# Cross-attention block with rotary embeddings and an NF4-quantized gated feed-forward layer

A Trainium2 kernel in Tile, and a series of changes to it. Each change is traced through the code, then its result is given.

The kernel projects keys, values and the first queries, runs 64 attention steps (8 key heads, 8 batch rows, 4 query heads per step), then a gated feed-forward layer. Each fp32 operand of a projection is split into a high and a low float32r part by `split`, and `product` adds three matmuls per pair in one PSUM bank. NF4 quantization of the feed-forward weights is a generator, `quantize`, that `pump` advances in credits between the other work, while `store` and `end_store` write its results. Staging buffers, PSUM banks and the `qr` tiles are slots shared by tag, and each tile takes its slot at its first write. Semaphores follow from the tile reads and writes in program order, so the order in which closures such as those in `later`, `todo` and `plan` are called decides what each read sees.

## The inputs

The reference program's inputs, by name, type and shape:

~~~text
x: float32 [8, 128, 512]
ctx_4096: float32 [8, 128, 512]
mask_1x1xSxS2_bk0: bool [1, 1, 128, 128]
L0_xattn_Wq: float32 [512, 4096]
L0_xattn_Wk: float32 [512, 1024]
L0_xattn_Wv: float32 [512, 1024]
L0_xattn_Wo: float32 [4096, 512]
L0_ffn_w1: float32 [1376, 512]
L0_ffn_w2: float32 [1376, 512]
L0_ffn_w3: float32 [512, 1376]
~~~

## The kernel

This version passes the check below.

~~~python
import math
from contextlib import ExitStack
import numpy as np
import concourse.bass as bass
import concourse.tile as tile
from concourse import mybir
from concourse.masks import make_identity
from concourse._compat import with_exitstack
F32 = mybir.dt.float32
F32R = mybir.dt.float32r
BF16 = mybir.dt.bfloat16
I32 = mybir.dt.int32
U8 = mybir.dt.uint8
AF = mybir.ActivationFunctionType
ALU = mybir.AluOpType
AX = mybir.AxisListType
P = 128
B, T, D = 8, 128, 512
NH, NKV, HD = 32, 8, 128
G = NH // NKV
H = 1376
KT = D // P
NHT = (H + P - 1) // P
EPS = 1e-5
ATTN_MULT = 0.08838834764831845
CAP = 30.0
BLK = 64
NG = 44
NF4 = np.array(
    [-1.0, -0.6961928009986877, -0.5250730514526367, -0.39491748809814453,
     -0.28444138169288635, -0.18477343022823334, -0.09105003625154495, 0.0,
     0.07958029955625534, 0.16093020141124725, 0.24611230194568634,
     0.33791524171829224, 0.44070982933044434, 0.5626170039176941,
     0.7229568362236023, 1.0], dtype=np.float32)
BOUNDS = (NF4[:-1] + NF4[1:]) * np.float32(0.5)
BIG = 2.0 ** 100
NEG = [i for i in range(15) if NF4[i] < 0]
POS = [i for i in range(15) if NF4[i + 1] > 0]
def tables():
    e = np.arange(0, HD, 2, dtype=np.float32)
    inv = (np.float32(1.0) / np.float32(10000.0) ** (e / np.float32(HD))).astype(np.float32)
    phase = np.arange(T, dtype=np.float32)[:, None] * inv[None, :]
    phase = np.tile(phase, (1, 2)).T
    cos, sin = np.cos(phase).astype(np.float32), np.sin(phase).astype(np.float32)
    sgn = sin.copy()
    sgn[:HD // 2] *= -1
    bias = np.array([np.nextafter(BOUNDS[i], np.float32(np.inf)) if i in NEG else -BOUNDS[i]
                     for i in range(15)] + [0], dtype=np.float32) * np.float32(BIG)
    return (np.ascontiguousarray(np.stack([cos, sgn], axis=1)),
            np.ascontiguousarray(np.broadcast_to(bias, (P, 16))))
@with_exitstack
def block_kernel(ctx: ExitStack, tc: tile.TileContext, x, ctxt, mask, wq, wk, wv, wo, w1, w2, w3, w12t, w3_t,
                 rope_tab, nf_bias, out):
    nc = tc.nc
    V, S, Q, E = nc.vector, nc.scalar, nc.gpsimd, nc.tensor
    cp = ctx.enter_context(tc.tile_pool(name="const", bufs=1))
    dram = ctx.enter_context(tc.tile_pool(name="dram", bufs=1, space=bass.MemoryType.DRAM))
    ps = ctx.enter_context(tc.tile_pool(name="ps", bufs=2, space=bass.MemoryType.PSUM))
    tp = ctx.enter_context(tc.tile_pool(name="tp", bufs=2))
    nf = ctx.enter_context(tc.tile_pool(name="nf", bufs=2))
    xp = ctx.enter_context(tc.tile_pool(name="xp", bufs=2))
    ctx.enter_context(tc.manual_schedule())
    def bank(tag, name):
        shape = [P, 1024 if tag == "pv" else 512]
        return ps.tile(shape, F32, tag=tag, name=name, bufs=2 if tag == "q" else 1)[:, :512]
    w12t_d = dram.tile([NHT, 2, P, 2, KT, P], F32, name="w12t_d")
    kr_d = dram.tile([NKV, 2, P, 512], F32, name="kr_d")
    v_d = dram.tile([NKV, P, B, HD], F32, name="v_d")
    scale_d = dram.tile([2, 2, 8, NHT * P], F32, name="scale_d")
    scale3_d = dram.tile([2, NG + 2, 4, P], F32, name="scale3_d")
    ident = cp.tile([P, P], F32, name="ident")
    make_identity(nc, ident)
    warm = bank("pv", "warm")
    for k in range(16):
        E.transpose(warm[:, k % 4 * P:(k % 4 + 1) * P], ident, ident)
    tab = cp.tile([P, 2, T], F32, name="tab")
    bias = cp.tile([P, 16], F32, name="bias")
    acc = [cp.tile([P, D], F32, name=f"acc{b}") for b in range(B)]
    def rsqrt(v, y, n, name, E=V):
        i = tp.tile([P, n], I32, tag="rs_i", name=f"i_{name}")
        t = tp.tile([P, n], F32, tag="rs_t", name=f"t_{name}")
        V.tensor_single_scalar(i, v.bitcast(I32), 1, op=ALU.logical_shift_right)
        V.tensor_scalar(y.bitcast(I32), i, -1.0, float(0x5F3759DF), ALU.mult, ALU.add)
        for _ in range(3):
            E.tensor_tensor(t, y, y, ALU.mult)
            if E is V:
                E.scalar_tensor_tensor(t, t, -0.5, v, ALU.mult, ALU.mult)
                E.scalar_tensor_tensor(y, t, 1.5, y, ALU.add, ALU.mult)
            else:
                E.tensor_tensor(t, t, v, ALU.mult)
                E.tensor_scalar(t, t, -0.5, 1.5, ALU.mult, ALU.add)
                E.tensor_tensor(y, y, t, ALU.mult)
    def rsqrt_apart(v, y, n, name):
        p = ps.tile([P, 1024], F32, tag="c", name=f"rp_{name}", bufs=1)
        i, r = p[:, :n].bitcast(I32), p[:, 512:512 + n]
        t = tp.tile([P, n], F32, tag="rs_t", name=f"t_{name}")
        V.tensor_single_scalar(i, v.bitcast(I32), 1, op=ALU.logical_shift_right)
        V.tensor_scalar(r.bitcast(I32), i, -1.0, float(0x5F3759DF), ALU.mult, ALU.add)
        for k in range(3):
            V.tensor_tensor(t, v, r, ALU.mult)
            V.scalar_tensor_tensor(t, t, -0.5, r, ALU.mult, ALU.mult)
            V.scalar_tensor_tensor(y if k == 2 else r, t, 1.5, r, ALU.add, ALU.mult)
    class LayerNorm:
        def __init__(self, bs, name):
            self.bs, self.name = list(bs), name
            self.mv = tp.tile([P, len(self.bs), 2], F32, tag="ln_mv", name=f"mv_{name}")
        def sums(self, b):
            st = tp.tile([P, 6], F32, tag="ln_st", name=f"st_{self.name}_{b}")
            V.bn_stats(st, acc[b])
            V.bn_aggr(self.mv[:, self.bs.index(b)], st)
        def finish(self, engine=V, apart=False):
            n = len(self.bs)
            self.y = tp.tile([P, n], F32, tag="ln_y", name=f"y_{self.name}")
            v = tp.tile([P, n], F32, tag="ln_v", name=f"v_{self.name}")
            if apart:
                S.activation(v, self.mv[:, :, 1], AF.Copy, bias=EPS)
                rsqrt_apart(v, self.y, n, self.name)
                return
            V.tensor_single_scalar(v, self.mv[:, :, 1], EPS, op=ALU.add)
            rsqrt(v, self.y, n, self.name, engine)
        def rows(self, b, tag="xn"):
            i = self.bs.index(b)
            xn = tp.tile([P, D], F32, tag=tag, name=f"xn_{self.name}_{b}")
            V.tensor_scalar(xn, acc[b], self.mv[:, i, 0:1], self.y[:, i:i + 1], ALU.subtract, ALU.mult)
            return xn
    def split(hi, lo, src, engine):
        S.copy(hi, src)
        engine.tensor_tensor(lo, src, hi, ALU.subtract)
    def transposed(hi, lo, src, name, tag):
        pt = bank(tag, f"pt_{name}")
        for k in range(KT):
            E.transpose(pt[:, k * P:(k + 1) * P], src[:, k * P:(k + 1) * P], ident)
        return lambda: split(hi, lo, pt.rearrange("p (k t) -> p k t", k=KT), V)
    def product(out, pairs, start=True, stop=True, high=False):
        n = len(pairs)
        for i, ((ah, al), (bh, bl)) in enumerate(pairs):
            three = [(ah, bh), (al, bh), (ah, bl)] if high else [(ah, bl), (ah, bh), (al, bh)]
            for j, (a, b) in enumerate(three):
                E.matmul(out, a, b, start=start and i + j == 0, stop=stop and i == n - 1 and j == 2)
    def scales(a, r, w):
        V.tensor_reduce(a, blocks(w), AX.X, ALU.max, apply_absolute_value=True)
        Q.tensor_single_scalar(r, a, 2.0 ** -126, op=ALU.max)
        return lambda: V.reciprocal(r, r)
    def blocks(ap):
        return ap.rearrange("p (b k) -> p b k", k=BLK)
    class Unit:
        p = P
        def tile(self, tag, name, dtype=F32, bufs=2):
            return nf.tile([P, 1024], dtype, tag=tag, name=f"{name}_{self.name}", bufs=bufs)[:self.p, :self.n]
        def bound(self, i):
            m = self.tile("nf_m", f"nm_{i}", BF16, 3)
            up = i in POS
            S.activation(m, self.w, AF.Relu, bias=bias[:self.p, i:i + 1], scale=BIG if up else -BIG)
            step = float(NF4[i + 1] - NF4[i])
            if i == NEG[-1]:
                self.c = ps.tile([P, 1024], F32, tag="c", name=f"nc_{self.name}", bufs=1)[:self.p, :self.n]
                V.tensor_single_scalar(self.c, m, step, op=ALU.min)
            else:
                V.scalar_tensor_tensor(self.c, m, step, self.c, ALU.min,
                                       ALU.subtract if i == POS[0] else ALU.add)
        def normalize(self):
            Q.tensor_tensor(self.w, self.w, self.s, ALU.mult)
        def begin(self):
            self.s = self.scale(0)
    class Down(Unit):
        def __init__(self, h0, h1):
            self.name, self.tiles = f"w3_{h0}", range(h0 // P, (h1 + P - 1) // P)
            self.p, self.n = min(P, h1 - h0), len(self.tiles) * D
        def part(self, t, h):
            i = h - self.tiles[0]
            return t[:, i * D:(i + 1) * D]
        def scale(self, t):
            s = self.tile("nf_s", f"s{t}")
            for h in self.tiles:
                g = 1 + h * P // 32
                src = scale3_d[t, g:g + self.p // 32].rearrange("g e p -> g (e p)")
                for j in range(self.p // 32):
                    nc.sync.dma_start(self.part(s, h)[j * 32:(j + 1) * 32], src[j:j + 1].to_broadcast([32, D]))
            return s
        def load(self):
            self.w = self.tile("nf_w", "w")
            for h in self.tiles:
                nc.sync.dma_start(self.part(self.w, h), w3_t[h * P:h * P + self.p])
            self.s = self.scale(1)
        def finish(self):
            V.tensor_tensor(self.w, self.c, self.s, ALU.mult)
            for h in self.tiles:
                fresh.append(lambda tag, h=h: self.store(h))
        def store(self, h):
            pool, tag, bufs = (f1, "w3t", 8) if h < 8 else (nf, "nf_t", 2) if h < 10 else (xp, "wide", 2)
            t = w3t[h] = pool.tile([P, 2, KT, P], F32R, tag=tag, name=f"w3t_{h}", bufs=bufs)
            own = t.rearrange("p i k c -> p i (k c)")[:self.p].rearrange("p i (c e) -> p i e c", e=4)
            split(own[:, 0], own[:, 1], self.part(self.w, h).rearrange("p (e c) -> p e c", e=4), Q)
    class Up(Unit):
        def __init__(self, js, start, r):
            self.name, self.js, self.start, self.r = f"w12_{js[0]}_{start}", js, start, r
            self.n = len(js) * KT * r
        def parts(self, t):
            n = KT * self.r
            return [(j, t[:, i * n:(i + 1) * n].rearrange("p (k h) -> p k h", k=KT)) for i, j in enumerate(self.js)]
        def scale(self, t):
            s = self.tile("nf_s", f"s{t}")
            for j, part in self.parts(s):
                for half in range(2):
                    src = scale_d[t, j, half::2, self.start:self.start + self.r]
                    nc.sync.dma_start(part[half * BLK:(half + 1) * BLK],
                                      src.unsqueeze(0).to_broadcast([BLK, KT, self.r]))
            return s
        def load(self):
            self.w = self.tile("nf_w", "w")
            n = min(H - self.start, self.r)
            if n < self.r:
                Q.memset(self.w, 0.0)
            for j, part in self.parts(self.w):
                nc.sync.dma_start(part[:, :, :n],
                                  w12t[j].rearrange("k p h -> p k h")[:, :, self.start:self.start + n])
            self.s = self.scale(1)
        def finish(self):
            V.tensor_tensor(self.w, self.c, self.s, ALU.mult)
            for j, part in self.parts(self.w):
                for i in range(self.r // P):
                    fresh.append(lambda tag, h=self.start // P + i, j=j, src=part[:, :, i * P:(i + 1) * P]:
                                 self.store(h, j, src))
        def store(self, h, j, src):
            t = nf.tile([P, 2, KT, P], F32R, tag="nf_t", name=f"dqt_{h}_{j}")
            split(t[:, 0], t[:, 1], src, Q)
            nc.sync.dma_start(w12t_d[h, j], t.bitcast(F32))
    class Scales:
        def __init__(self, h):
            self.h = h
        def load(self):
            self.w = nf.tile([P, 2 * D], F32, tag="nf_t", name=f"ws_{self.h}")
            rows = slice(self.h * P, min(H, self.h * P + P))
            n = rows.stop - rows.start
            if n < P:
                Q.memset(self.w, 0.0)
            for j, w in enumerate((w1, w2)):
                nc.sync.dma_start(self.w[:n, j * D:(j + 1) * D], w[rows])
        def find(self):
            self.s = nf.tile([P, 2, 16], F32, tag="nf_ar", name=f"ar_{self.h}")
            last = scales(self.s[:, 0], self.s[:, 1], self.w)
            def later():
                last()
                fresh.append(self.turn)
            return later
        def turn(self, tag):
            pt = bank(tag, f"pt_ar_{self.h}")[:2 * 16, :P]
            E.transpose(pt, self.s.rearrange("p t b -> p (t b)"), ident)
            def later():
                t = nf.tile([2 * 16, P], F32, tag="nf_st", name=f"art_{self.h}", bufs=1)
                S.copy(t, pt)
                nc.sync.dma_start(scale_d.rearrange("t j b h -> (t j b) h")[:, self.h * P:(self.h + 1) * P], t)
            stored.append(later)
    class Scales3:
        nb = 4 * H // BLK
        s = cp.tile([P, 2, nb], F32, name="ar3")
        def __init__(self, u):
            self.u, self.cols = u, slice(u * 1024, min(4 * H, u * 1024 + 1024))
        def load(self):
            self.w = nf.tile([P, 2 * D], F32, tag="nf_t", name=f"ws3_{self.u}")[:, :self.cols.stop - self.cols.start]
            nc.sync.dma_start(self.w, w3.rearrange("(p e) h -> p (e h)", e=4)[:, self.cols])
        def find(self):
            own = slice(self.cols.start // BLK, self.cols.stop // BLK)
            last = scales(self.s[:, 0, own], self.s[:, 1, own], self.w)
            def later():
                last()
                if self.cols.stop == 4 * H:
                    fresh.append(self.turn)
            return later
        def turn(self, tag):
            pt = bank(tag, "pt_ar3").rearrange("b (t p) -> b t p", p=P)[:self.nb, :2]
            for t in range(2):
                E.transpose(pt[:, t], self.s[:, t], ident)
            def later():
                art = nf.tile([self.nb, 2, P], F32, tag="nf_t", name="art3")
                S.copy(art, pt)
                half = self.nb // 4 + 1
                for e in range(4):
                    first = (0, 21, 43, 64)[e]
                    g = 1 - e % 2
                    for t in range(2):
                        nc.sync.dma_start(
                            scale3_d[t, g:g + 2 * half, e].rearrange("(b g) p -> b g p", g=2),
                            art[first:first + half, t].unsqueeze(1).to_broadcast([half, 2, P]))
            stored.append(later)
    fresh, to_store, stored = [], [], []
    ups = [Up((j,), h * P, 2 * P) for h in range(0, NHT - 1, 2) for j in range(2)] + [Up((0, 1), (NHT - 1) * P, P)]
    units = ups + [Down(h, min(H, h + 2 * P)) for h in range(0, H, 2 * P)]
    both = [Scales(h) for h in range(NHT)]
    found = {0: [(6, both[2]), (12, both[3])]}
    found.update({i: [(12, both[3 + i])] for i in range(1, 8)})
    for i in range(6):
        found.setdefault(3 + i, []).append((14, Scales3(i)))
    def quantize():
        invert = None
        for i, u in enumerate(units):
            for k, b in enumerate(NEG[::-1] + POS):
                u.bound(b)
                if invert:
                    invert()
                    invert = None
                for when, s in found.get(i, ()):
                    if k == when - 4:
                        s.load()
                    if k == when:
                        yield 1
                        invert = s.find()
                if k == 2:
                    u.begin()
                if i + 1 < len(units):
                    if k == (6 if isinstance(units[i + 1], Down) else 10):
                        units[i + 1].load()
                    if k == 13:
                        units[i + 1].normalize()
                yield u.n / 1024
                if k == 14:
                    u.finish()
                    yield u.n / 1024
    credit = [0]
    stream = quantize()
    def pump(n):
        credit[0] += n
        while credit[0] > 0:
            credit[0] -= next(stream, n + credit[0])
    def store(tag="s"):
        if to_store:
            to_store.pop(0)(tag)
        to_store.extend(fresh)
        fresh.clear()
    def end_store():
        if stored:
            stored.pop()()
    def wide(name, pool=xp):
        return pool.tile([P, 2, KT, 512], F32R, tag="wide", name=name)
    wp = ctx.enter_context(tc.tile_pool(name="wp", bufs=2))
    a1 = ctx.enter_context(tc.tile_pool(name="a1", bufs=1))
    with ExitStack() as c1:
        xT = [wide(f"xT_{i}") for i in range(2)]
        cosq = a1.tile([P, T], F32, name="cosq")
        sgnq = a1.tile([P, T], F32, name="sgnq")
        mt = a1.tile([P, T], F32, name="mt")
        qr = {}
        raw_pool = []
        early = list(acc)
        def stage(src, shape, name):
            if early:
                raw = early.pop(0)
            else:
                raw = raw_pool[-1].tile([P, 512], F32, tag="raw", name=f"raw_{name}", bufs=3 if len(raw_pool) > 1 else 4)
            if len(shape) == 3:
                raw = raw.rearrange("p (k n) -> p k n", k=shape[1])
            nc.sync.dma_start(raw, src)
            return raw
        def columns(w, h, name):
            raw = stage(w[h], [P, KT, HD], name)
            t = wp.tile([P, 2, KT, HD], F32R, tag="wq", name=name, bufs=6)
            return t, lambda: split(t[:, 0], t[:, 1], raw, V if name == "wk_0" else Q)
        def rope(dst, src, cos, sgn, name, engine=None, apart=False):
            hd = HD // 2
            every = lambda ap: ap.unsqueeze(1).to_broadcast([P, 4, T])
            src4 = src.rearrange("p (b t) -> p b t", t=T)
            c = src4 if engine is V and apart else tp.tile([P, 4, T], F32, tag="t1", name=f"rc_{name}")
            s = tp.tile([P, 4, T], F32, tag="t2", name=f"rs_{name}")
            S.copy(s[:hd], src4[hd:])
            S.copy(s[hd:], src4[:hd])
            V.tensor_tensor(c, src4, every(cos), ALU.mult)
            Q.tensor_tensor(s, s, every(sgn), ALU.mult)
            return lambda: (engine or Q).tensor_tensor(dst, c, s, ALU.add)
        wqt, todo = {}, {}
        def load_q(kv, g):
            wqt[kv, g], todo["q", kv, g] = columns(wq, kv * G + g, f"wq_{kv}_{g}")
        def q_proj(u, g):
            kv, half = divmod(u, 2)
            if g == 0:
                qr[u] = a1.tile([P, 4, G, T], F32, tag="qr", name=f"qr_{u}", bufs=2)
            pq = bank("q", f"pq_{u}_{g}")
            w, t = wqt[kv, g], xT[half]
            product(pq, [((w[:, 0, k], w[:, 1, k]), (t[:, 0, k], t[:, 1, k])) for k in range(KT)])
            return lambda: rope(qr[u][:, :, g, :], pq, cosq, sgnq, f"q{u}_{g}", V if u < 2 else None, u == 1)
        with ExitStack() as c3:
            kv1 = c3.enter_context(tc.tile_pool(name="kv1", bufs=2))
            raw_pool.append(kv1)
            kv1.tile([P, 32], F32, name="apart_1", bufs=1)
            cT = [kv1.tile([P, KT, B * T], F32R, name=f"cT_{i}", bufs=1) for i in range(2)]
            wkt, wvt = {}, {}
            vs = a1.tile([P, 4, 4, HD], F32, tag="qr", name="vs", bufs=2)
            def load_c(half, k):
                cols = slice(half * 512, half * 512 + 512)
                raw = stage(ctxt[k * P:(k + 1) * P, cols], [P, 512], f"c_{half}_{k}")
                return lambda: split(cT[0][:, k, cols], cT[1][:, k, cols], raw, V)
            def load_v(j, k):
                raw = stage(wv[k * P:(k + 1) * P, j * 512:(j + 1) * 512], [P, 512], f"wv_{j}_{k}")
                if (j, k // 2) not in wvt:
                    wvt[j, k // 2] = kv1.tile([P, 2, 2, 512], F32R, tag="wv", name=f"wv_{j}_{k}", bufs=3)
                t = wvt[j, k // 2]
                return lambda: split(t[:, 0, k % 2], t[:, 1, k % 2], raw, (V, Q)[j])
            def load_k(kv, _):
                wkt[kv], later = columns(wk, kv, f"wk_{kv}")
                return later
            def load_first_q(g, _):
                load_q(0, g)
                return todo["q", 0, g]
            def k_proj(kv, half):
                cols = slice(half * 512, half * 512 + 512)
                pk = bank("q", f"pk_{kv}_{half}")
                w = wkt[kv]
                product(pk, [((w[:, 0, k], w[:, 1, k]), (cT[0][:, k, cols], cT[1][:, k, cols])) for k in range(KT)],
                        high=(kv, half) == (0, 0))
                def later():
                    kr = kv1.tile([P, 512], F32, tag="kr", name=f"kr_{kv}_{half}")
                    add = rope(kr.rearrange("p (b t) -> p b t", t=T), pk, tab[:, 0], tab[:, 1], f"k{kv}_{half}",
                               V if kv < 3 else Q)
                    def last():
                        add()
                        nc.sync.dma_start(kr_d[kv, half], kr)
                    return last
                return later
            def v_proj(j, b):
                own = slice(b * T, b * T + T)
                pv = bank(("pv", "wo")[b % 2], f"pvp_{j}_{b}")
                product(pv, [((cT[0][:, k, own], cT[1][:, k, own]),
                              (wvt[j, k // 2][:, 0, k % 2], wvt[j, k // 2][:, 1, k % 2])) for k in range(KT)])
                def later():
                    v = vs[:, b % 4]
                    S.copy(v, pv.rearrange("p (a d) -> p a d", a=4))
                    return lambda: nc.sync.dma_start(
                        v_d[4 * j:4 * j + 4, :, b, :].rearrange("a p d -> p a d"), v)
                return later
            mk8 = a1.tile([P, T], U8, name="mk8")
            def masks():
                mf = tp.tile([P, P], F32, tag="xn", name="mf")
                V.tensor_copy(mf, mk8)
                ones = tp.tile([P, P], F32, tag="xn", name="ones")
                Q.memset(ones, 1.0)
                some = tp.tile([P, T], F32, tag="t_some", name="some", bufs=1)
                def turn():
                    pm = bank("s", "pm")
                    E.transpose(pm[:, :T], mf, ident)
                    V.tensor_copy(mt, pm[:, :T])
                def count():
                    pa = bank("s", "pa")
                    E.matmul(pa[:, :T], ones, mt, start=True, stop=True)
                    V.tensor_single_scalar(some, pa[:, :T], 1.0, op=ALU.min)
                    V.tensor_tensor(cosq, tab[:, 0], some, ALU.mult)
                    V.tensor_tensor(sgnq, tab[:, 1], some, ALU.mult)
                    V.tensor_scalar(some, some, -1.0, 1.0, ALU.mult, ALU.add)
                    V.tensor_tensor(mt, mt, some, ALU.max)
                steps.extend([turn, count])
            def normal(b):
                own = slice(b % 4 * T, b % 4 * T + T)
                return transposed(xT[b // 4][:, 0, :, own], xT[b // 4][:, 1, :, own], xn.pop(b), f"x{b}", "s")
            tiles = [("k", 0, 0), ("k", 1, 0), ("k", 2, 0), ("k", 0, 1), ("k", 1, 1), ("k", 2, 1),
                     ("v", 0, 0), ("v", 0, 1), ("k", 3, 0), ("v", 0, 2), ("k", 3, 1), ("v", 0, 3),
                     ("k", 4, 0), ("v", 0, 4), ("k", 4, 1), ("v", 0, 5), ("k", 5, 0), ("v", 0, 6),
                     ("k", 5, 1), ("v", 0, 7), ("k", 6, 0), ("k", 6, 1), ("k", 7, 0), ("v", 1, 0),
                     ("v", 1, 1), ("k", 7, 1)] + [("v", 1, b) for b in range(2, B)] + [("q", 0, g) for g in range(G)]
            make = {"k": k_proj, "v": v_proj, "q": q_proj}
            plan = [[] for _ in range(len(tiles) + 1)]
            def load_tab(*_):
                nc.sync.dma_start(tab, rope_tab)
                return lambda: None
            load = {"t": load_tab, "k": load_k, "c": load_c, "v": load_v, "q": load_first_q}
            loads = [(-1, "k", 0, 0)] + [(-1, "c", 0, k) for k in range(KT)]
            loads += [(-1, "k", 1, 0), (-1, "t", 0, 0), (0, "k", 2, 0), (0, "c", 1, 0), (0, "c", 1, 1), (1, "c", 1, 2), (1, "c", 1, 3)]
            loads += [(2, "v", 0, 0), (2, "v", 0, 1), (3, "v", 0, 2), (3, "v", 0, 3), (5, "k", 3, 0), (9, "k", 4, 0)]
            loads += [(12, "k", 5, 0), (15, "k", 6, 0), (17, "v", 1, 0), (18, "v", 1, 1), (19, "k", 7, 0)]
            loads += [(20, "v", 1, 2), (21, "v", 1, 3)] + [(24 + 2 * g, "q", g, 0) for g in range(G)]
            ready = []
            def advance(n):
                while True:
                    while loads and (early or len(ready) < 4) and loads[0][0] < n + 7:
                        when, what, i, j = loads.pop(0)
                        ready.append((when, load[what](i, j)))
                    if not ready or ready[0][0] > n:
                        return
                    ready.pop(0)[1]()
            plan[2] += [lambda: nc.sync.dma_start(bias, nf_bias), both[0].load]
            plan[3] += [lambda: nc.sync.dma_start(mk8, mask)]
            plan[4] += [both[1].load]
            inverts = []
            plan[6] += [lambda: inverts.append(both[0].find())]
            plan[7] += [lambda: inverts.pop()()]
            plan[8] += [lambda: inverts.append(both[1].find())]
            plan[9] += [lambda: inverts.pop()()]
            plan[12] += [units[0].load]
            plan[14] += [units[0].normalize]
            for b in range(B):
                plan[2 + b].append(lambda b=b: nc.sync.dma_start(acc[b], x[b]))
            ln = LayerNorm(range(B), "x")
            xn, turned = {}, {}
            advance(-1)
            for b in range(B):
                plan[7 + b].append(lambda b=b: ln.sums(b))
                plan[18 + 2 * b].append(lambda b=b: xn.update({b: ln.rows(b)}))
                plan[19 + 2 * b].append(lambda b=b: turned.update({b: normal(b)}))
                plan[20 + 2 * b].append(lambda b=b: turned[b]())
            steps = []
            plan[6].append(masks)
            plan[10].append(lambda: steps.pop(0)())
            plan[12].append(lambda: steps.pop(0)())
            plan[15].append(lambda: ln.finish(apart=True))
            evac, last = None, None
            for n, (what, i, j) in enumerate(tiles):
                done = evac() if evac else None
                evac = make[what](i, j)
                if last:
                    last()
                last = done
                advance(n)
                end_store()
                for f in plan[n]:
                    f()
                if 9 <= n < 19:
                    store()
                if n >= 33:
                    store("wo")
                if n >= 15 and n != 17:
                    pump(1)
            last()
            evac()()
            for f in plan[len(tiles)]:
                f()
        at = c1.enter_context(tc.tile_pool(name="at", bufs=2))
        raw_pool.append(at)
        wot, krt, vt, em, aT, ad = {}, {}, {}, {}, {}, {}
        def load_o(kv, g):
            h = kv * G + g
            raw = stage(wo[h * HD:(h + 1) * HD], [P, D], f"wo_{kv}_{g}")
            t = wot[kv, g] = at.tile([P, 2, D], F32R, tag="wo", name=f"wo_{kv}_{g}", bufs=8)
            todo["o", kv, g] = lambda: split(t[:, 0], t[:, 1], raw, Q if kv else V)
        def load_kv(kv):
            for half in range(2):
                krt[kv, half] = at.tile([P, 512], F32, tag="kr", name=f"krt_{kv}_{half}", bufs=4)
                nc.sync.dma_start(krt[kv, half], kr_d[kv, half])
            vt[kv] = at.tile([P, B, HD + 1], F32, tag="v", name=f"vt_{kv}")
            nc.sync.dma_start(vt[kv][:, :, :HD], v_d[kv])
            Q.memset(vt[kv][:, :, HD:], 1.0)
        def where(i):
            u, bb = divmod(i, 4)
            return u, u // 2, (u % 2) * 4 + bb, bb
        def scores(i):
            u, kv, b, bb = where(i)
            pl = bank("s", f"pl_{i}")
            E.matmul(pl, krt[kv, u % 2][:, bb * T:(bb + 1) * T], qr[u][:, bb].rearrange("p g t -> p (g t)"),
                     start=True, stop=True)
            th = at.tile([P, 512], F32, tag="th", name=f"th_{i}", bufs=3)
            S.activation(th, pl, AF.Tanh, scale=ATTN_MULT / CAP)
            S.activation(th, th, AF.Exp, scale=CAP)
            em[i] = th.rearrange("p (g t) -> p g t", g=G)
            Q.tensor_tensor(em[i], em[i], mt.unsqueeze(1).to_broadcast([P, G, T]), ALU.mult)
        def values(i):
            u, kv, b, bb = where(i)
            ad[i] = at.tile([P, G, HD], F32, tag="ad", name=f"ad_{i}")
            pv = ps.tile([P, G, 256], F32, tag="pv", name=f"pv_{i}", bufs=1)
            for g in range(G):
                E.matmul(pv[:, g, :HD + 1], em[i][:, g], vt[kv][:, b], start=True, stop=True)
            rs = tp.tile([P, G], F32, tag="rs", name=f"rs_{i}")
            V.reciprocal(rs.unsqueeze(2), pv[:, :, HD:HD + 1])
            V.tensor_tensor(ad[i], pv[:, :, :HD], rs.unsqueeze(2).to_broadcast([P, G, HD]), ALU.mult)
        def turn(i):
            aT[i] = at.tile([P, 2, G, T], F32R, tag="aT", name=f"aT_{i}")
            transposed(aT[i][:, 0], aT[i][:, 1], ad[i].rearrange("p g d -> p (g d)"), f"a{i}", "q")()
        def project(i):
            u, kv, b, bb = where(i)
            po = bank("wo", f"po_{i}")
            product(po, [((aT[i][:, 0, g], aT[i][:, 1, g]), (wot[kv, g][:, 0], wot[kv, g][:, 1]))
                         for g in range(G)])
            V.tensor_tensor(acc[b], acc[b], po, ALU.add)
        load_kv(0)
        early.append(tp.tile([P, 512], F32, tag="xn", name="raw_wo_0"))
        for g in range(G):
            load_o(0, g)
        end_store()
        N = 2 * NKV * 4
        xT2 = {}
        def normal2(b, xn, tag):
            if b % 4 == 0:
                xT2[b // 4] = wide(f"xT2_{b // 4}")
            t = xT2[b // 4]
            own = slice(b % 4 * T, b % 4 * T + T)
            return transposed(t[:, 0, :, own], t[:, 1, :, own], xn, f"y{b}", tag)
        w12, hT, ups = {}, {}, []
        def load_w12(h):
            w12[h] = [wp.tile([P, 2, KT, P], F32R, tag="wq", name=f"w12_{h}_{j}", bufs=6) for j in range(2)]
            for j in range(2):
                nc.gpsimd.dma_start(w12[h][j], w12t_d[h, j])
        def gate_up(half, h, pool=None, between=None):
            t = xT2[half]
            pg, pu = bank("q", f"pg_{half}_{h}"), bank(("pv", "wo")[len(ups) % 2], f"pu_{half}_{h}")
            ups.append(h)
            def one(w, p):
                product(p, [((w[:, 0, k], w[:, 1, k]), (t[:, 0, k], t[:, 1, k])) for k in range(KT)])
            one(w12[h][0], pg)
            if between:
                between()
            one(w12[h][1], pu)
            if h % 4 == 0:
                shape, name = [P, min(4, NHT - h), 512], f"hT_{half}_{h}"
                if h == 0:
                    hT[half, 0] = a1.tile(shape, F32, tag="qr", name=name, bufs=2)
                else:
                    hT[half, h // 4] = pool.tile(shape, F32, tag="hT", name=name, bufs=4)
            def later():
                sg = tp.tile([P, 512], F32, tag="t1", name=f"sg_{half}_{h}")
                S.activation(sg, pg, AF.Silu)
                V.tensor_tensor(hT[half, h // 4][:, h % 4], sg, pu, ALU.mult)
            return later
        due = {0: [("o", 0, 0), ("o", 0, 1)], 1: [("o", 0, 2), ("o", 0, 3)]}
        xn = {}
        def turned(ks, tags):
            for f in [normal2(k, xn[k], tag) for k, tag in zip(ks, tags)]:
                f()
        for i in range(N):
            u, kv, b, bb = where(i)
            s8 = i % 8
            if kv + 1 < NKV:
                if s8 == 0:
                    load_kv(kv + 1)
                if s8 < 4:
                    load_q(kv + 1, s8)
                else:
                    load_o(kv + 1, s8 - 4)
                due.setdefault(i + (2 if i < 4 else 1), []).append(("q" if s8 < 4 else "o", kv + 1, s8 % 4))
            tiles = {0: (0, 1), 1: (2,), 2: (3,), 3: ()}.get(i, (bb,)) if u + 1 < 2 * NKV else ()
            later = [q_proj(u + 1, g) for g in tiles]
            later = [f() for f in later[:1]] + later[1:]
            if i > 3:
                store()
                end_store()
            pump(1.5 if 2 < i < 58 else 1 if i == 58 else 0)
            if 0 <= i - 3:
                project(i - 3)
            if i in (59, 61):
                ln = LayerNorm((i - 59, i - 58), f"y{i - 59}")
            if 0 <= i - 2:
                turn(i - 2)
            if 59 <= i < 63:
                ln.sums(i - 59)
            if 0 <= i - 1:
                values(i - 1)
            scores(i)
            later = later[:1] + [f() for f in later[1:]]
            if i == 61:
                xn.update({k: pair.rows(k, "xn") for k in (0, 1)})
            for f in later:
                f()
            pump(1.65 if 2 < i < 58 else 2 if i == 58 else 1 if i < 2 else 0)
            if i == 62:
                turned((0, 1), "qq")
            if i in (60, 62):
                ln.finish(Q)
                pair = ln
            for k in due.pop(i, ()):
                todo[k]()
            if i >= 61:
                load_w12(i - 61)
        project(N - 3)
        turn(N - 2)
        values(N - 1)
        xn.update({k: pair.rows(k, "t2") for k in (2, 3)})
        turned((2,), "s")
        turned((3,), "s")
        ln = LayerNorm((4, 5), "y1")
        ln.sums(4)
        ln.sums(5)
        project(N - 2)
        turn(N - 1)
        ln.finish()
        xn.update({k: ln.rows(k) for k in (4, 5)})
        ln = LayerNorm((6, 7), "y2")
        ln.sums(6)
        evac = gate_up(0, 0, between=lambda: project(N - 1))
        ln.sums(7)
        turned((4, 5), ("s", "wo"))
        ln.finish()
        xn.update({k: ln.rows(k, "t2") for k in (6, 7)})
        evac()
        evac = gate_up(0, 1)
        turned((6, 7), ("s", "pv"))
    f1 = ctx.enter_context(tc.tile_pool(name="f1", bufs=2))
    f1.tile([P, 32], F32, name="apart_2", bufs=1)
    w3t, hs = {}, {}
    last_hs, last_at = [(6, 0), (6, 1), (7, 0), (7, 1)], []
    def split_h(b, i):
        n = min(4, NHT - 4 * i)
        if (b, i) in last_hs:
            w = last_hs.index((b, i))
            if not last_at:
                last_at.append(wide("hs_67"))
            t = hs[b, i] = last_at[0][:, :, :, w * P:(w + 1) * P]
        else:
            t = hs[b, i] = wp.tile([P, 2, KT, P], F32R, tag="wq", name=f"hs_{b}_{i}", bufs=6)
        split(t[:, 0, :n], t[:, 1, :n], hT[b // 4, i][:, :, b % 4 * T:b % 4 * T + T], V)
    order = [(0, 2), (1, 0), (1, 1), (1, 2)] + [(half, h) for h in range(3, NHT) for half in range(2)]
    most = [(b, i) for b in range(6) for i in range(2)]
    down = most + [(b, 2) for b in (4, 0, 1, 2, 3, 5)] + [(b, i) for b in range(6, B) for i in range(3)]
    to_split = [k for k in down if k not in last_hs]
    last = len(order) - 1
    w12_at = {1: 3, 2: 4, 5: 5, 7: 6, 9: 7, 11: 8, 13: 9, 15: 10}
    for n, (half, h) in enumerate(order):
        evac()
        evac = gate_up(half, h, f1)
        pump((3.45 if n < last - 3 else 2.6) if n > 0 else 0)
        store()
        if n in w12_at:
            load_w12(w12_at[n])
        if n >= last - 3:
            split_h(*to_split.pop(0))
    evac()
    pv = ps.tile([P, 1024], F32, tag="pv", name="pd_45", bufs=1)
    pd = [bank("q", "pd_0"), bank("q", "pd_1"), bank("s", "pd_2"), bank("wo", "pd_3"), pv[:, :512], pv[:, 512:]]
    pairs = {}
    for b, i in down:
        if to_split:
            split_h(*to_split.pop(0))
        if i == 2 and b < 4:
            split_h(*last_hs[b])
        mine = pairs.setdefault(b, [])
        for h in range(4 * i, min(NHT, 4 * i + 4)):
            m = min(P, H - h * P)
            t, s = w3t[h].rearrange("p i k c -> p i (k c)"), hs[b, i]
            mine.append(((s[:m, 0, h % 4], s[:m, 1, h % 4]), (t[:m, 0], t[:m, 1])))
        if (b, i) in most:
            if i == 1:
                product(pd[b], mine, stop=False)
                mine.clear()
            pump(2)
            store()
        elif i == 2:
            o = f1.tile([P, D], F32, tag="o", name=f"o_{b}", bufs=4)
            parts = 2 if b == B - 1 else 1
            for j in range(parts):
                own = slice(j * D // parts, (j + 1) * D // parts)
                to = pd[b] if b < 6 else bank(("q", "q", "s")[b - 6 + j], f"pd_{b}_{j}")
                product(to[:, own], [(s, (th[:, own], tl[:, own])) for s, (th, tl) in mine], start=b >= 6)
                V.tensor_tensor(o[:, own], acc[b][:, own], to[:, own], ALU.add)
                nc.sync.dma_start(out[b][:, own], o[:, own])
_INS = ["x", "ctx_4096", "mask_1x1xSxS2_bk0", "L0_xattn_Wq", "L0_xattn_Wk", "L0_xattn_Wv",
        "L0_xattn_Wo", "L0_ffn_w1", "L0_ffn_w2", "L0_ffn_w3"]
def laid_out(name, a):
    if a.dtype == np.bool_:
        return a.reshape(a.shape[-2:])
    if name == "ctx_4096":
        return np.ascontiguousarray(a.reshape(B * T, D).T)
    if name in ("L0_xattn_Wq", "L0_xattn_Wk"):
        return np.ascontiguousarray(a.reshape(KT, P, -1, HD).transpose(2, 1, 0, 3))
    return a
def kernel(**inputs):
    import concourse.bacc as bacc
    from concourse.bass_utils import run_bass_kernel_spmd
    nc = bacc.Bacc("TRN2", target_bir_lowering=False, num_devices=1)
    arrays, args = {}, []
    for name in _INS:
        arrays[f"in_{name}"] = laid_out(name, np.ascontiguousarray(inputs[name]))
    arrays["in_w12t"] = np.stack([np.asarray(inputs[f"L0_ffn_w{j}"]).T.reshape(KT, P, H) for j in (1, 2)])
    arrays["in_w3t"] = np.asarray(inputs["L0_ffn_w3"]).reshape(P, 4, H).transpose(2, 1, 0).reshape(H, D)
    arrays["in_rope"], arrays["in_bias"] = tables()
    for name, a in arrays.items():
        args.append(nc.dram_tensor(name, a.shape, mybir.dt.from_np(a.dtype), kind="ExternalInput").ap())
    args.append(nc.dram_tensor("out", (B, T, D), F32, kind="ExternalOutput").ap())
    with tile.TileContext(nc) as tc:
        block_kernel(tc, *args)
    r = run_bass_kernel_spmd(nc, [arrays], core_ids=[0])
    return r.results[0]["out"]
~~~

## The check

Each version is built for the chip and then run in the instruction-level simulator with its race detector on. The run must end, and the outputs must be finite and agree with the reference within bounds. A version can fail by a data race (a PSUM bank conflict among them), a semaphore race, a deadlock, NaN or inf, wrong values, a read of memory that it has not written, or a refusal by the build. The simulator fills memory that was never written with NaN and refuses most reads of bytes that still belong to an earlier tile. Tile gives a tile its slot at its first write; tiles of one tag take their slots in the order in which the code first writes them, while other ready work may be reordered; a deadlock over slots is found when the kernel is built.

## Change 1, to the kernel above

~~~diff
--- before.py
+++ after.py
@@ -46,7 +46,7 @@
     sgn[:HD // 2] *= -1
     bias = np.array([np.nextafter(BOUNDS[i], np.float32(np.inf)) if i in NEG else -BOUNDS[i]
                      for i in range(15)] + [0], dtype=np.float32) * np.float32(BIG)
-    return (np.ascontiguousarray(np.stack([cos, sgn], axis=1)),
+    return (np.ascontiguousarray(np.stack([cos, sgn])),
             np.ascontiguousarray(np.broadcast_to(bias, (P, 16))))
 @with_exitstack
 def block_kernel(ctx: ExitStack, tc: tile.TileContext, x, ctxt, mask, wq, wk, wv, wo, w1, w2, w3, w12t, w3_t,
@@ -131,12 +131,12 @@
         for k in range(KT):
             E.transpose(pt[:, k * P:(k + 1) * P], src[:, k * P:(k + 1) * P], ident)
         return lambda: split(hi, lo, pt.rearrange("p (k t) -> p k t", k=KT), V)
-    def product(out, pairs, start=True, stop=True, high=False):
+    def product(out, pairs, start=True, stop=True):
         n = len(pairs)
         for i, ((ah, al), (bh, bl)) in enumerate(pairs):
-            three = [(ah, bh), (al, bh), (ah, bl)] if high else [(ah, bl), (ah, bh), (al, bh)]
-            for j, (a, b) in enumerate(three):
-                E.matmul(out, a, b, start=start and i + j == 0, stop=stop and i == n - 1 and j == 2)
+            E.matmul(out, ah, bl, start=start and i == 0, stop=False)
+            E.matmul(out, ah, bh, start=False, stop=False)
+            E.matmul(out, al, bh, start=False, stop=stop and i == n - 1)
     def scales(a, r, w):
         V.tensor_reduce(a, blocks(w), AX.X, ALU.max, apply_absolute_value=True)
         Q.tensor_single_scalar(r, a, 2.0 ** -126, op=ALU.max)
@@ -355,11 +355,11 @@
             raw = stage(w[h], [P, KT, HD], name)
             t = wp.tile([P, 2, KT, HD], F32R, tag="wq", name=name, bufs=6)
             return t, lambda: split(t[:, 0], t[:, 1], raw, V if name == "wk_0" else Q)
-        def rope(dst, src, cos, sgn, name, engine=None, apart=False):
+        def rope(dst, src, cos, sgn, name, engine=None):
             hd = HD // 2
             every = lambda ap: ap.unsqueeze(1).to_broadcast([P, 4, T])
             src4 = src.rearrange("p (b t) -> p b t", t=T)
-            c = src4 if engine is V and apart else tp.tile([P, 4, T], F32, tag="t1", name=f"rc_{name}")
+            c = tp.tile([P, 4, T], F32, tag="t1", name=f"rc_{name}")
             s = tp.tile([P, 4, T], F32, tag="t2", name=f"rs_{name}")
             S.copy(s[:hd], src4[hd:])
             S.copy(s[hd:], src4[:hd])
@@ -376,7 +376,7 @@
             pq = bank("q", f"pq_{u}_{g}")
             w, t = wqt[kv, g], xT[half]
             product(pq, [((w[:, 0, k], w[:, 1, k]), (t[:, 0, k], t[:, 1, k])) for k in range(KT)])
-            return lambda: rope(qr[u][:, :, g, :], pq, cosq, sgnq, f"q{u}_{g}", V if u < 2 else None, u == 1)
+            return lambda: rope(qr[u][:, :, g, :], pq, cosq, sgnq, f"q{u}_{g}", V if u < 1 else None)
         with ExitStack() as c3:
             kv1 = c3.enter_context(tc.tile_pool(name="kv1", bufs=2))
             raw_pool.append(kv1)
@@ -404,8 +404,7 @@
                 cols = slice(half * 512, half * 512 + 512)
                 pk = bank("q", f"pk_{kv}_{half}")
                 w = wkt[kv]
-                product(pk, [((w[:, 0, k], w[:, 1, k]), (cT[0][:, k, cols], cT[1][:, k, cols])) for k in range(KT)],
-                        high=(kv, half) == (0, 0))
+                product(pk, [((w[:, 0, k], w[:, 1, k]), (cT[0][:, k, cols], cT[1][:, k, cols])) for k in range(KT)])
                 def later():
                     kr = kv1.tile([P, 512], F32, tag="kr", name=f"kr_{kv}_{half}")
                     add = rope(kr.rearrange("p (b t) -> p b t", t=T), pk, tab[:, 0], tab[:, 1], f"k{kv}_{half}",
@@ -457,11 +456,11 @@
             make = {"k": k_proj, "v": v_proj, "q": q_proj}
             plan = [[] for _ in range(len(tiles) + 1)]
             def load_tab(*_):
-                nc.sync.dma_start(tab, rope_tab)
+                nc.sync.dma_start(tab, rope_tab.rearrange("c d t -> d c t"))
                 return lambda: None
             load = {"t": load_tab, "k": load_k, "c": load_c, "v": load_v, "q": load_first_q}
             loads = [(-1, "k", 0, 0)] + [(-1, "c", 0, k) for k in range(KT)]
-            loads += [(-1, "k", 1, 0), (-1, "t", 0, 0), (0, "k", 2, 0), (0, "c", 1, 0), (0, "c", 1, 1), (1, "c", 1, 2), (1, "c", 1, 3)]
+            loads += [(-1, "t", 0, 0), (-1, "k", 1, 0), (0, "k", 2, 0), (0, "c", 1, 0), (0, "c", 1, 1), (1, "c", 1, 2), (1, "c", 1, 3)]
             loads += [(2, "v", 0, 0), (2, "v", 0, 1), (3, "v", 0, 2), (3, "v", 0, 3), (5, "k", 3, 0), (9, "k", 4, 0)]
             loads += [(12, "k", 5, 0), (15, "k", 6, 0), (17, "v", 1, 0), (18, "v", 1, 1), (19, "k", 7, 0)]
             loads += [(20, "v", 1, 2), (21, "v", 1, 3)] + [(24 + 2 * g, "q", g, 0) for g in range(G)]
@@ -605,7 +604,7 @@
                 S.activation(sg, pg, AF.Silu)
                 V.tensor_tensor(hT[half, h // 4][:, h % 4], sg, pu, ALU.mult)
             return later
-        due = {0: [("o", 0, 0), ("o", 0, 1)], 1: [("o", 0, 2), ("o", 0, 3)]}
+        due = {0: [("o", 0, 0)], 1: [("o", 0, 1), ("o", 0, 2), ("o", 0, 3)]}
         xn = {}
         def turned(ks, tags):
             for f in [normal2(k, xn[k], tag) for k, tag in zip(ks, tags)]:
@@ -623,23 +622,22 @@
                 due.setdefault(i + (2 if i < 4 else 1), []).append(("q" if s8 < 4 else "o", kv + 1, s8 % 4))
             tiles = {0: (0, 1), 1: (2,), 2: (3,), 3: ()}.get(i, (bb,)) if u + 1 < 2 * NKV else ()
             later = [q_proj(u + 1, g) for g in tiles]
-            later = [f() for f in later[:1]] + later[1:]
-            if i > 3:
+            later = [f() for f in later]
+            if i > 1:
                 store()
                 end_store()
-            pump(1.5 if 2 < i < 58 else 1 if i == 58 else 0)
+            pump(1.5 if 2 < i < 58 else 1 if i in (0, 1, 58, 59) else 0)
             if 0 <= i - 3:
                 project(i - 3)
             if i in (59, 61):
                 ln = LayerNorm((i - 59, i - 58), f"y{i - 59}")
+            if 59 <= i < 63:
+                ln.sums(i - 59)
             if 0 <= i - 2:
                 turn(i - 2)
-            if 59 <= i < 63:
-                ln.sums(i - 59)
             if 0 <= i - 1:
                 values(i - 1)
             scores(i)
-            later = later[:1] + [f() for f in later[1:]]
             if i == 61:
                 xn.update({k: pair.rows(k, "xn") for k in (0, 1)})
             for f in later:
~~~

The change lays the rope table out as two stacked planes, fixes one matmul order in `product`, gives `rope` an SBUF `c` throughout, and moves evacuations, `wo` splits, stores and pumps in the attention loop. Two things are to be checked: whether the `raw` slots of `wo_0_1` to `wo_0_3` are released without waiting on DMAs queued behind `load_q`, and whether `Down.store` first runs after `f1` exists.

`wo_0_0` uses the `early` tile, and `wo_0_1` to `wo_0_3` fill the three `raw` slots, so `load_q(1, 0)` at i = 0 waits for the split of `wo_0_1`, which `due[1]` runs on `S` and `V` at the end of i = 1. The DMAs feeding these splits are queued before the loop. The projection phase pumps 20 credits, 18 of them for unit 0, so the four pumps of i = 0 and 1 run k = 2 to 5 of unit 1. The only DMAs they queue come from `u.begin()`, and only `units[1].finish()` after k = 14 reads that tile. `units[1].w` was loaded and normalized during unit 0. No instruction ahead of the splits needs a DMA behind `load_q`. The two ropes of i = 0 also fit the two slots of `t1` and `t2`.

Units 0 to 10 cost 191 credits, and the first `Down` finishes only once 206 are used. The attention loop ends at 20 + 4 + 55 × 3.15 + 3 + 1 = 201.25. That `finish` therefore runs at n = 2 of the `order` loop, and `Down.store(0)` at n = 3, after `f1` is created.

Verdict: it passes the check.

Result: the version passed the check.

## Change 2, to the kernel above

This one passes the check and is taken as given; a later change starts from it.

~~~diff
--- before.py
+++ after.py
@@ -354,7 +354,7 @@
         def columns(w, h, name):
             raw = stage(w[h], [P, KT, HD], name)
             t = wp.tile([P, 2, KT, HD], F32R, tag="wq", name=name, bufs=6)
-            return t, lambda: split(t[:, 0], t[:, 1], raw, V if name == "wk_0" else Q)
+            return t, lambda: split(t[:, 0], t[:, 1], raw, Q)
         def rope(dst, src, cos, sgn, name, engine=None, apart=False):
             hd = HD // 2
             every = lambda ap: ap.unsqueeze(1).to_broadcast([P, 4, T])
@@ -394,6 +394,17 @@
                     wvt[j, k // 2] = kv1.tile([P, 2, 2, 512], F32R, tag="wv", name=f"wv_{j}_{k}", bufs=3)
                 t = wvt[j, k // 2]
                 return lambda: split(t[:, 0, k % 2], t[:, 1, k % 2], raw, (V, Q)[j])
+            def load_k3(k, _):
+                raw = stage(wk[:3, :, k].rearrange("v p c -> p v c"), [P, 3, HD], f"wk3_{k}")
+                for kv in range(3):
+                    if k == 0:
+                        wkt[kv] = wp.tile([P, 2, KT, HD], F32R, tag="wq", name=f"wk_{kv}", bufs=6)
+                def later():
+                    for kv in range(3):
+                        S.copy(wkt[kv][:, 0, k], raw[:, kv])
+                    for kv in range(3):
+                        V.tensor_tensor(wkt[kv][:, 1, k], raw[:, kv], wkt[kv][:, 0, k], ALU.subtract)
+                return later
             def load_k(kv, _):
                 wkt[kv], later = columns(wk, kv, f"wk_{kv}")
                 return later
~~~

## Change 3, to the kernel above

~~~diff
--- before.py
+++ after.py
@@ -354,7 +354,7 @@
         def columns(w, h, name):
             raw = stage(w[h], [P, KT, HD], name)
             t = wp.tile([P, 2, KT, HD], F32R, tag="wq", name=name, bufs=6)
-            return t, lambda: split(t[:, 0], t[:, 1], raw, V if name == "wk_0" else Q)
+            return t, lambda: split(t[:, 0], t[:, 1], raw, V if name in ("wk_0", "wk_1") else Q)
         def rope(dst, src, cos, sgn, name, engine=None, apart=False):
             hd = HD // 2
             every = lambda ap: ap.unsqueeze(1).to_broadcast([P, 4, T])
@@ -402,7 +402,7 @@
                 return todo["q", 0, g]
             def k_proj(kv, half):
                 cols = slice(half * 512, half * 512 + 512)
-                pk = bank("q", f"pk_{kv}_{half}")
+                pk = bank({(2, 0): "s", (0, 1): "wo", (6, 1): "wo"}.get((kv, half), "q"), f"pk_{kv}_{half}")
                 w = wkt[kv]
                 product(pk, [((w[:, 0, k], w[:, 1, k]), (cT[0][:, k, cols], cT[1][:, k, cols])) for k in range(KT)],
                         high=(kv, half) == (0, 0))
@@ -496,8 +496,8 @@
                 plan[20 + 2 * b].append(lambda b=b: turned[b]())
             steps = []
             plan[6].append(masks)
-            plan[10].append(lambda: steps.pop(0)())
-            plan[12].append(lambda: steps.pop(0)())
+            plan[9].append(lambda: steps.pop(0)())
+            plan[13].append(lambda: steps.pop(0)())
             plan[15].append(lambda: ln.finish(apart=True))
             evac, last = None, None
             for n, (what, i, j) in enumerate(tiles):
@@ -515,7 +515,7 @@
                 if n >= 33:
                     store("wo")
                 if n >= 15 and n != 17:
-                    pump(1)
+                    pump(2 if n in (24, 28) else 1)
             last()
             evac()()
             for f in plan[len(tiles)]:
@@ -527,7 +527,7 @@
             h = kv * G + g
             raw = stage(wo[h * HD:(h + 1) * HD], [P, D], f"wo_{kv}_{g}")
             t = wot[kv, g] = at.tile([P, 2, D], F32R, tag="wo", name=f"wo_{kv}_{g}", bufs=8)
-            todo["o", kv, g] = lambda: split(t[:, 0], t[:, 1], raw, Q if kv else V)
+            todo["o", kv, g] = lambda: split(t[:, 0], t[:, 1], raw, Q if kv or g > 1 else V)
         def load_kv(kv):
             for half in range(2):
                 krt[kv, half] = at.tile([P, 512], F32, tag="kr", name=f"krt_{kv}_{half}", bufs=4)
@@ -605,7 +605,7 @@
                 S.activation(sg, pg, AF.Silu)
                 V.tensor_tensor(hT[half, h // 4][:, h % 4], sg, pu, ALU.mult)
             return later
-        due = {0: [("o", 0, 0), ("o", 0, 1)], 1: [("o", 0, 2), ("o", 0, 3)]}
+        due = {0: [("o", 0, 0)], 1: [("o", 0, g) for g in range(1, G)]}
         xn = {}
         def turned(ks, tags):
             for f in [normal2(k, xn[k], tag) for k, tag in zip(ks, tags)]:
@@ -623,7 +623,10 @@
                 due.setdefault(i + (2 if i < 4 else 1), []).append(("q" if s8 < 4 else "o", kv + 1, s8 % 4))
             tiles = {0: (0, 1), 1: (2,), 2: (3,), 3: ()}.get(i, (bb,)) if u + 1 < 2 * NKV else ()
             later = [q_proj(u + 1, g) for g in tiles]
-            later = [f() for f in later[:1]] + later[1:]
+            if i != 2:
+                later = [f() for f in later[:1]] + later[1:]
+            if i == 0:
+                later.pop(0)()
             if i > 3:
                 store()
                 end_store()
@@ -634,17 +637,24 @@
                 ln = LayerNorm((i - 59, i - 58), f"y{i - 59}")
             if 0 <= i - 2:
                 turn(i - 2)
+            if i == 2:
+                later = [later[0]()]
             if 59 <= i < 63:
                 ln.sums(i - 59)
             if 0 <= i - 1:
                 values(i - 1)
+            if i in (1, 2):
+                later.pop(0)()
+                if i == 1:
+                    todo[due[1].pop(0)]()
             scores(i)
-            later = later[:1] + [f() for f in later[1:]]
+            if i == 0:
+                later = [later[0]()]
             if i == 61:
                 xn.update({k: pair.rows(k, "xn") for k in (0, 1)})
             for f in later:
                 f()
-            pump(1.65 if 2 < i < 58 else 2 if i == 58 else 1 if i < 2 else 0)
+            pump(1.65 if 2 < i < 58 else 2 if i == 58 else 0)
             if i == 62:
                 turned((0, 1), "qq")
             if i in (60, 62):
@@ -654,11 +664,11 @@
                 todo[k]()
             if i >= 61:
                 load_w12(i - 61)
+        xn.update({k: pair.rows(k, "t2") for k in (2, 3)})
         project(N - 3)
+        turned((2,), "s")
         turn(N - 2)
         values(N - 1)
-        xn.update({k: pair.rows(k, "t2") for k in (2, 3)})
-        turned((2,), "s")
         turned((3,), "s")
         ln = LayerNorm((4, 5), "y1")
         ln.sums(4)
@@ -700,7 +710,7 @@
     for n, (half, h) in enumerate(order):
         evac()
         evac = gate_up(half, h, f1)
-        pump((3.45 if n < last - 3 else 2.6) if n > 0 else 0)
+        pump((3.6 if n < last - 3 else 2.6) if n > 0 else 0)
         store()
         if n in w12_at:
             load_w12(w12_at[n])
~~~

The change assigns some `pk` tiles to other PSUM tags, moves some splits between engines, and reorders rope evacuations, `wo` splits, pumps and second-norm work. Two things are to be checked: whether every `rope` begun by `q_proj` has its returned add into `qr` run exactly once before `scores` reads it, and whether the `raw` slots of `wo_0_1` to `wo_0_3` free without waiting on later work.

At i = 0 `later` holds two rope calls. The first is called and `later.pop(0)()` runs its add; after `scores(0)`, `later = [later[0]()]` calls the second, and the final loop runs that add. At i = 1 the rope of g = 2 is called at once, and `later.pop(0)()` after `values(0)` runs its add. At i = 2 the rope of g = 3 is called after `turn(0)` and its add is popped before `scores(2)`. At i = 3 there is no tile, and from i = 4 the single rope is called first and its add last. All four slices of `qr[1]` are written once, ahead of `scores(4)`.

`wo_0_1` to `wo_0_3` fill the three `raw` slots, with DMAs queued before the loop. At i = 1 `due[1].pop(0)` splits `wo_0_1`, and the end of the step splits the other two on `S` and `Q`. Both pumps give 0 for i below 3, so no stream DMA is queued between `load_q(1, 0)` and these splits. The work ahead of the splits reads `krt[0, 0]`, `vt[0]`, `qr[0]`, `xT[1]` and `wqt[0, g]`, all issued earlier. The slots free without any later DMA.

Verdict: it passes the check.

Result: the version passed the check.

## Change 4, on top of change 2

~~~diff
--- before.py
+++ after.py
@@ -348,7 +348,7 @@
             else:
                 raw = raw_pool[-1].tile([P, 512], F32, tag="raw", name=f"raw_{name}", bufs=3 if len(raw_pool) > 1 else 4)
             if len(shape) == 3:
-                raw = raw.rearrange("p (k n) -> p k n", k=shape[1])
+                raw = raw[:, :shape[1] * shape[2]].rearrange("p (k n) -> p k n", k=shape[1])
             nc.sync.dma_start(raw, src)
             return raw
         def columns(w, h, name):
@@ -526,7 +526,7 @@
                 if n >= 33:
                     store("wo")
                 if n >= 15 and n != 17:
-                    pump(1)
+                    pump(2 if n in (24, 28) else 1)
             last()
             evac()()
             for f in plan[len(tiles)]:
@@ -538,7 +538,7 @@
             h = kv * G + g
             raw = stage(wo[h * HD:(h + 1) * HD], [P, D], f"wo_{kv}_{g}")
             t = wot[kv, g] = at.tile([P, 2, D], F32R, tag="wo", name=f"wo_{kv}_{g}", bufs=8)
-            todo["o", kv, g] = lambda: split(t[:, 0], t[:, 1], raw, Q if kv else V)
+            todo["o", kv, g] = lambda: split(t[:, 0], t[:, 1], raw, Q if kv or g > 1 else V)
         def load_kv(kv):
             for half in range(2):
                 krt[kv, half] = at.tile([P, 512], F32, tag="kr", name=f"krt_{kv}_{half}", bufs=4)
@@ -616,7 +616,7 @@
                 S.activation(sg, pg, AF.Silu)
                 V.tensor_tensor(hT[half, h // 4][:, h % 4], sg, pu, ALU.mult)
             return later
-        due = {0: [("o", 0, 0), ("o", 0, 1)], 1: [("o", 0, 2), ("o", 0, 3)]}
+        due = {0: [("o", 0, 0)], 1: [("o", 0, g) for g in range(1, G)]}
         xn = {}
         def turned(ks, tags):
             for f in [normal2(k, xn[k], tag) for k, tag in zip(ks, tags)]:
@@ -634,7 +634,10 @@
                 due.setdefault(i + (2 if i < 4 else 1), []).append(("q" if s8 < 4 else "o", kv + 1, s8 % 4))
             tiles = {0: (0, 1), 1: (2,), 2: (3,), 3: ()}.get(i, (bb,)) if u + 1 < 2 * NKV else ()
             later = [q_proj(u + 1, g) for g in tiles]
-            later = [f() for f in later[:1]] + later[1:]
+            if i != 2:
+                later = [f() for f in later[:1]] + later[1:]
+            if i == 0:
+                later.pop(0)()
             if i > 3:
                 store()
                 end_store()
~~~

The change lets `stage` return a view narrower than its buffer, pumps more in the projection phase, and moves `wo` splits and the first rope evacuations of the attention loop. Two things are to be checked: whether the `raw` slots that `load_q` reuses are released by splits that can run first, and whether each add that `rope` returns for `qr[1]` is called before `scores` reads that tile.

Every three-dimensional shape that is staged here is `[P, KT, HD]`, 4 × 128 = 512 columns, so the new slice in `stage` keeps the whole buffer. `wo_0_1` to `wo_0_3` hold the three `raw` slots, their DMAs precede the loop, and `due[1]` splits all three at the end of i = 1. With 22 credits pumped before the loop, the pumps of i = 0 and 1 run k = 4 and 5 of unit 1, which queue no DMA. Nothing ahead of the splits waits on `load_q`, so this place holds.

`rope` writes its destination only in the lambda it returns. At i = 0 `later` becomes the add of g = 0 and the uncalled rope of g = 1. `later.pop(0)()` runs that add, leaving the rope at index 0, which `later[:1]` keeps uncalled. `for f in later:` then calls the rope and drops its add. At i = 2 the rope of g = 3 is skipped by `if i != 2:` and meets the same end.

`qr[1]` reuses the slot of `vs`, since tag "qr" has two slots and `qr[0]` holds the other. `scores(4)` reads all four g of `qr[1][:, 0]`, and two of them are still bytes of `vs`.

Verdict: it reads memory that it has not written, or goes out of bounds.

Result: the version read memory that it had not written, or went out of bounds.

~~~text
RuntimeError: Attempt to read data for sbuf tensor qr_1_1222 (id: 196) accessed memory that's potentially conflicting with
  - vs_129 (line 386, id: 25)
~~~

## Change 5, on top of change 3

~~~diff
--- before.py
+++ after.py
@@ -348,13 +348,13 @@
             else:
                 raw = raw_pool[-1].tile([P, 512], F32, tag="raw", name=f"raw_{name}", bufs=3 if len(raw_pool) > 1 else 4)
             if len(shape) == 3:
-                raw = raw.rearrange("p (k n) -> p k n", k=shape[1])
+                raw = raw[:, :shape[1] * shape[2]].rearrange("p (k n) -> p k n", k=shape[1])
             nc.sync.dma_start(raw, src)
             return raw
         def columns(w, h, name):
             raw = stage(w[h], [P, KT, HD], name)
             t = wp.tile([P, 2, KT, HD], F32R, tag="wq", name=name, bufs=6)
-            return t, lambda: split(t[:, 0], t[:, 1], raw, V if name in ("wk_0", "wk_1") else Q)
+            return t, lambda: split(t[:, 0], t[:, 1], raw, Q)
         def rope(dst, src, cos, sgn, name, engine=None, apart=False):
             hd = HD // 2
             every = lambda ap: ap.unsqueeze(1).to_broadcast([P, 4, T])
@@ -394,18 +394,50 @@
                     wvt[j, k // 2] = kv1.tile([P, 2, 2, 512], F32R, tag="wv", name=f"wv_{j}_{k}", bufs=3)
                 t = wvt[j, k // 2]
                 return lambda: split(t[:, 0, k % 2], t[:, 1, k % 2], raw, (V, Q)[j])
+            def load_k3(k, _):
+                raw = stage(wk[:3, :, k].rearrange("v p c -> p v c"), [P, 3, HD], f"wk3_{k}")
+                for kv in range(3):
+                    if k == 0:
+                        wkt[kv] = wp.tile([P, 2, KT, HD], F32R, tag="wq", name=f"wk_{kv}", bufs=6)
+                def later():
+                    for kv in range(3):
+                        S.copy(wkt[kv][:, 0, k], raw[:, kv])
+                    for kv in range(3):
+                        V.tensor_tensor(wkt[kv][:, 1, k], raw[:, kv], wkt[kv][:, 0, k], ALU.subtract)
+                return later
             def load_k(kv, _):
                 wkt[kv], later = columns(wk, kv, f"wk_{kv}")
                 return later
             def load_first_q(g, _):
                 load_q(0, g)
                 return todo["q", 0, g]
+            three = []
+            def k_three(half):
+                cols = slice(half * 512, half * 512 + 512)
+                if half == 0:
+                    pks = [bank(tag, f"pk_{kv}_0") for kv, tag in enumerate(("q", "q", "wo"))]
+                else:
+                    pc = ps.tile([P, 1024], F32, tag="c", name="pk_01_1", bufs=1)
+                    pks = [pc[:, :512], pc[:, 512:], bank("s", "pk_2_1")]
+                for k in range(KT):
+                    steps = [(kv, i) for i in range(3) for kv in range(3)]
+                    if (half, k) != (0, 0):
+                        steps.sort()
+                    for kv, i in steps:
+                        a, b = ((0, 0), (0, 1), (1, 0))[i]
+                        E.matmul(pks[kv], wkt[kv][:, a, k], cT[b][:, k, cols], start=k + i == 0,
+                                 stop=(k, i) == (KT - 1, 2))
+                three.extend(pks)
             def k_proj(kv, half):
-                cols = slice(half * 512, half * 512 + 512)
-                pk = bank({(2, 0): "s", (0, 1): "wo", (6, 1): "wo"}.get((kv, half), "q"), f"pk_{kv}_{half}")
-                w = wkt[kv]
-                product(pk, [((w[:, 0, k], w[:, 1, k]), (cT[0][:, k, cols], cT[1][:, k, cols])) for k in range(KT)],
-                        high=(kv, half) == (0, 0))
+                if kv < 3:
+                    if kv == 0:
+                        k_three(half)
+                    pk = three.pop(0)
+                else:
+                    cols = slice(half * 512, half * 512 + 512)
+                    pk = bank("wo" if (kv, half) == (6, 1) else "q", f"pk_{kv}_{half}")
+                    w = wkt[kv]
+                    product(pk, [((w[:, 0, k], w[:, 1, k]), (cT[0][:, k, cols], cT[1][:, k, cols])) for k in range(KT)])
                 def later():
                     kr = kv1.tile([P, 512], F32, tag="kr", name=f"kr_{kv}_{half}")
                     add = rope(kr.rearrange("p (b t) -> p b t", t=T), pk, tab[:, 0], tab[:, 1], f"k{kv}_{half}",
@@ -459,9 +491,9 @@
             def load_tab(*_):
                 nc.sync.dma_start(tab, rope_tab)
                 return lambda: None
-            load = {"t": load_tab, "k": load_k, "c": load_c, "v": load_v, "q": load_first_q}
-            loads = [(-1, "k", 0, 0)] + [(-1, "c", 0, k) for k in range(KT)]
-            loads += [(-1, "k", 1, 0), (-1, "t", 0, 0), (0, "k", 2, 0), (0, "c", 1, 0), (0, "c", 1, 1), (1, "c", 1, 2), (1, "c", 1, 3)]
+            load = {"t": load_tab, "w": load_k3, "k": load_k, "c": load_c, "v": load_v, "q": load_first_q}
+            loads = [(-1, what, *own) for k in range(KT) for what, own in (("c", (0, k)), ("w", (k, 0)))]
+            loads += [(-1, "t", 0, 0)] + [(k, "c", 1, k) for k in range(KT)]
             loads += [(2, "v", 0, 0), (2, "v", 0, 1), (3, "v", 0, 2), (3, "v", 0, 3), (5, "k", 3, 0), (9, "k", 4, 0)]
             loads += [(12, "k", 5, 0), (15, "k", 6, 0), (17, "v", 1, 0), (18, "v", 1, 1), (19, "k", 7, 0)]
             loads += [(20, "v", 1, 2), (21, "v", 1, 3)] + [(24 + 2 * g, "q", g, 0) for g in range(G)]
~~~

The change loads the first three key heads by `k` slice through `load_k3` and computes their projections together in `k_three`, one call per half. Two things are to be checked: whether every slice of `cT` in a half is split before the matmuls of `k_three` for that half are issued, and whether each of its PSUM banks holds one accumulation group until `rope` has read it.

`loads` now gives the second half of the context as `(k, "c", 1, k)`, so the splits of its slices k = 0, 1, 2, 3 are due at n = 0, 1, 2, 3. The loop issues `make[what](i, j)` first and calls `advance(n)` afterwards, and `advance` returns as soon as `ready[0][0] > n`. The first half is safe, because all its entries are marked -1 and run in `advance(-1)`.

At n = 3 the tile is `("k", 0, 1)`, so `k_proj(0, 1)` calls `k_three(1)`, which issues matmuls for all four k at once. By then `advance(2)` has split slices 0 to 2 only; slice 3 waits for `advance(3)`, later in the same iteration. At k = 3 the sorted steps start with `cT[0][:, 3, 512:1024]`, which no instruction has written.

The banks hold. Half 0 uses both "q" banks and "wo", half 1 the two banks of "c" and "s", with one `start` in each. The Trainium skill's page on PSUM says that such a first matmul clears bits in its own 2 KiB bank only, and the next users of these tags come after the ropes. The fault is the read of `cT[0]`.

Verdict: it reads memory that it has not written, or goes out of bounds.

Result: the version read memory that it had not written, or went out of bounds.

~~~text
RuntimeError: Attempt to read data for sbuf tensor cT_0_127 (id: 23) accessed memory that's uninitialized
~~~

## Change 6, on top of change 1

~~~diff
--- before.py
+++ after.py
@@ -622,11 +622,11 @@
                 due.setdefault(i + (2 if i < 4 else 1), []).append(("q" if s8 < 4 else "o", kv + 1, s8 % 4))
             tiles = {0: (0, 1), 1: (2,), 2: (3,), 3: ()}.get(i, (bb,)) if u + 1 < 2 * NKV else ()
             later = [q_proj(u + 1, g) for g in tiles]
-            later = [f() for f in later]
-            if i > 1:
+            later = [f() for f in later[:1]] + later[1:]
+            if i > 3:
                 store()
                 end_store()
-            pump(1.5 if 2 < i < 58 else 1 if i in (0, 1, 58, 59) else 0)
+            pump(1.5 if 2 < i < 58 else 1 if i == 58 else 0)
             if 0 <= i - 3:
                 project(i - 3)
             if i in (59, 61):
@@ -642,7 +642,7 @@
                 xn.update({k: pair.rows(k, "xn") for k in (0, 1)})
             for f in later:
                 f()
-            pump(1.65 if 2 < i < 58 else 2 if i == 58 else 1 if i < 2 else 0)
+            pump(1.65 if 2 < i < 58 else 2 if i == 58 else 0)
             if i == 62:
                 turned((0, 1), "qq")
             if i in (60, 62):
@@ -653,10 +653,10 @@
             if i >= 61:
                 load_w12(i - 61)
         project(N - 3)
+        xn.update({k: pair.rows(k, "t2") for k in (2, 3)})
+        turned((2,), "s")
         turn(N - 2)
         values(N - 1)
-        xn.update({k: pair.rows(k, "t2") for k in (2, 3)})
-        turned((2,), "s")
         turned((3,), "s")
         ln = LayerNorm((4, 5), "y1")
         ln.sums(4)
~~~

The change evacuates only the first query tile ahead of the attention work, trims early and late pumps and stores, and moves the second norm's rows for blocks 2 and 3 earlier. Two things are to be checked: whether the add `rope` returns for every tile in `later` is called before `scores` reads `qr`, and whether the remaining pumps store each `w3t` tile before the down products use it.

At i = 0 `tiles` is `(0, 1)`, so `later` starts with two rope calls from `q_proj`. The new line calls only the first, leaving the add of g = 0 and the uncalled rope of g = 1. The code that this change starts from has no further evacuation line after `scores(i)`, so the next use is `for f in later:`. It runs the add, then calls the rope, which fills `c` and `s` and returns an add that nobody calls. Every later step has at most one tile, so only `qr[1][:, :, 1, :]` is never written.

Tag "qr" has two slots, first taken by `vs` and `qr[0]`; `qr[1]` takes over the slot of `vs`. `scores(4)` reads `qr[1][:, 0]` for all four g, and the bytes of g = 1 still belong to `vs`.

The pumps suffice: 196.25 credits by the end of attention and 258.4 after the `order` loop. `w3t[7]` is stored in the first down iteration, before the second uses it, and `w3t[10]` in the twelfth, before the thirteenth. The fault comes earlier, at the fifth attention step.

Verdict: it reads memory that it has not written, or goes out of bounds.

Result: the version read memory that it had not written, or went out of bounds.

~~~text
RuntimeError: Attempt to read data for sbuf tensor qr_1_1213 (id: 193) accessed memory that's potentially conflicting with
  - vs_129 (line 386, id: 25)
~~~
